# Per-tile selection of the expert's first-layer weights in the MoE tile loop moved from GpSimd to the Vector engine

A Trainium2 kernel in raw Bass, reviewed for correctness before it was run.

## The reference

~~~python
import numpy as np
import jax
import jax.numpy as jnp
def _softmax(x, axis=-1):
    return jax.nn.softmax(x, axis=axis)
def _gelu(x):
    return jax.nn.gelu(x, approximate=True)
def _silu(x):
    return jax.nn.silu(x)
def _sigmoid(x):
    return jax.nn.sigmoid(x)
def _layernorm(x, axis=-1, eps=1e-05):
    m = jnp.mean(x, axis=axis, keepdims=True)
    v = jnp.var(x, axis=axis, keepdims=True)
    return (x - m) / jnp.sqrt(v + eps)
def _scatter_add(tgt, idx, src, axis=0):
    return tgt.at[idx].add(src)
def _segment_sum(src, seg, n):
    return jax.ops.segment_sum(src, seg, n)
kernel_name = 'mk_seq_postln_d2_jaxref_r8_4a9e5d'
def setup_inputs(seed: int=0):
    np.random.seed(seed)
    _w = jnp.asarray
    def _L0_attn_setup():
        import jax, jax.numpy as jnp
        import numpy as np
        import math
        HIDDEN = 128
        key = jax.random.key(seed)
        kx, kq, kk, kv = jax.random.split(key, 4)
        B, S, H = (4, 512, HIDDEN)
        scale = 1.0 / math.sqrt(H)
        x = jax.random.normal(kx, (B, S, H), dtype=jnp.float32)
        Wq = jax.random.normal(kq, (H, H), dtype=jnp.float32) * scale
        Wk = jax.random.normal(kk, (H, H), dtype=jnp.float32) * scale
        Wv = jax.random.normal(kv, (H, H), dtype=jnp.float32) * scale
        return {'x': x, 'Wq': Wq, 'Wk': Wk, 'Wv': Wv}
    _L0_attn_in = _L0_attn_setup()
    def _L0_ffn_setup():
        import jax, jax.numpy as jnp
        import numpy as np
        MIN_EXPERT_CAPACITY = 4
        CAPACITY_FACTOR = 1.0
        def _moe_forward(x, router_w, w1, b1, w2, b2):
            B, S, D = x.shape
            E = router_w.shape[1]
            G = 1
            T = B * S
            C = max(int(round(CAPACITY_FACTOR * T / E)), MIN_EXPERT_CAPACITY)
            xt = x.reshape(G, T, D)
            logits = jnp.einsum('gtd,de->gte', xt, router_w)
            probs = jax.nn.softmax(logits, axis=-1)
            gate = jnp.max(probs, axis=-1)
            idx = jnp.argmax(probs, axis=-1)
            emask = jax.nn.one_hot(idx, E, dtype=x.dtype)
            pos = jnp.cumsum(emask, axis=1) * emask - 1.0
            pos = pos.astype(jnp.int32)
            slot = jax.nn.one_hot(pos, C, dtype=x.dtype)
            dispatch = emask[..., None] * slot
            combine = dispatch * gate[..., None, None]
            expert_inputs = jnp.einsum('gtd,gtec->gecd', xt, dispatch)
            h = jax.nn.relu(jnp.einsum('gecd,edf->gecf', expert_inputs, w1) + b1[None, :, None, :])
            expert_outputs = jnp.einsum('gecf,efd->gecd', h, w2) + b2[None, :, None, :]
            out = jnp.einsum('gecd,gtec->gtd', expert_outputs, combine)
            return out.reshape(B, S, D)
        key = jax.random.key(seed)
        k0, k1, k2, k3 = jax.random.split(key, 4)
        B, S, D, E, F = (4, 256, 128, 8, 512)
        x = jax.random.normal(k0, (B, S, D), dtype=jnp.float32)
        router_w = jax.random.normal(k1, (D, E), dtype=jnp.float32) * D ** (-0.5)
        w1 = jax.random.normal(k2, (E, D, F), dtype=jnp.float32) * D ** (-0.5)
        b1 = jnp.zeros((E, F), dtype=jnp.float32)
        w2 = jax.random.normal(k3, (E, F, D), dtype=jnp.float32) * F ** (-0.5)
        b2 = jnp.zeros((E, D), dtype=jnp.float32)
        return {'x': x, 'router_w': router_w, 'w1': w1, 'b1': b1, 'w2': w2, 'b2': b2}
    _L0_ffn_in = _L0_ffn_setup()
    def _L1_attn_setup():
        import jax, jax.numpy as jnp
        import numpy as np
        B, L, D = (2, 256, 128)
        H, HD = (16, 64)
        LD = 32
        key = jax.random.key(seed)
        ks = jax.random.split(key, 6)
        s = lambda fan_in: 1.0 / np.sqrt(fan_in)
        x_bld = jax.random.normal(ks[0], (B, L, D), dtype=jnp.float32)
        Wq = jax.random.normal(ks[1], (D, H, HD), dtype=jnp.float32) * s(D)
        Wkv_down = jax.random.normal(ks[2], (D, LD), dtype=jnp.float32) * s(D)
        Wk_up = jax.random.normal(ks[3], (LD, H, HD), dtype=jnp.float32) * s(LD)
        Wv_up = jax.random.normal(ks[4], (LD, H, HD), dtype=jnp.float32) * s(LD)
        Wout = jax.random.normal(ks[5], (H, HD, D), dtype=jnp.float32) * s(H * HD)
        return {'x_bld': x_bld, 'Wq': Wq, 'Wkv_down': Wkv_down, 'Wk_up': Wk_up, 'Wv_up': Wv_up, 'Wout': Wout}
    _L1_attn_in = _L1_attn_setup()
    def _L1_ffn_setup():
        import jax, jax.numpy as jnp
        import numpy as np
        B, S, D, H, E = (4, 256, 128, 512, 8)
        key = jax.random.key(seed)
        ks = jax.random.split(key, 8)
        s_d = 1.0 / np.sqrt(D)
        s_h = 1.0 / np.sqrt(H)
        return {'x': jax.random.normal(ks[0], (B, S, D), dtype=jnp.float32), 'gate_w': jax.random.uniform(ks[1], (E, D), jnp.float32, -s_d, s_d), 'gate_b': jax.random.uniform(ks[2], (E,), jnp.float32, -s_d, s_d), 'w1': jax.random.uniform(ks[3], (E, H, D), jnp.float32, -s_d, s_d), 'b1': jax.random.uniform(ks[4], (E, H), jnp.float32, -s_d, s_d), 'w2': jax.random.uniform(ks[5], (E, D, H), jnp.float32, -s_h, s_h), 'b2': jax.random.uniform(ks[6], (E, D), jnp.float32, -s_h, s_h)}
    _L1_ffn_in = _L1_ffn_setup()
    _d = {'L0_attn_x': _L0_attn_in['x'], 'L0_attn_Wq': _L0_attn_in['Wq'], 'L0_attn_Wk': _L0_attn_in['Wk'], 'L0_attn_Wv': _L0_attn_in['Wv'], 'L0_ffn_router_w': _L0_ffn_in['router_w'], 'L0_ffn_w1': _L0_ffn_in['w1'], 'L0_ffn_b1': _L0_ffn_in['b1'], 'L0_ffn_w2': _L0_ffn_in['w2'], 'L0_ffn_b2': _L0_ffn_in['b2'], 'L1_attn_Wq': _L1_attn_in['Wq'], 'L1_attn_Wkv_down': _L1_attn_in['Wkv_down'], 'L1_attn_Wk_up': _L1_attn_in['Wk_up'], 'L1_attn_Wv_up': _L1_attn_in['Wv_up'], 'L1_attn_Wout': _L1_attn_in['Wout'], 'L1_ffn_gate_w': _L1_ffn_in['gate_w'], 'L1_ffn_gate_b': _L1_ffn_in['gate_b'], 'L1_ffn_w1': _L1_ffn_in['w1'], 'L1_ffn_b1': _L1_ffn_in['b1'], 'L1_ffn_w2': _L1_ffn_in['w2'], 'L1_ffn_b2': _L1_ffn_in['b2']}
    _x0 = _d['L0_attn_x']
    _d['L0_attn_x'] = jax.random.normal(jax.random.fold_in(jax.random.key(seed), 1), (2, 1024, 128), dtype=_x0.dtype)
    del _x0
    return _d
def reference(L0_attn_x, L0_attn_Wq, L0_attn_Wk, L0_attn_Wv, L0_ffn_router_w, L0_ffn_w1, L0_ffn_b1, L0_ffn_w2, L0_ffn_b2, L1_attn_Wq, L1_attn_Wkv_down, L1_attn_Wk_up, L1_attn_Wv_up, L1_attn_Wout, L1_ffn_gate_w, L1_ffn_gate_b, L1_ffn_w1, L1_ffn_b1, L1_ffn_w2, L1_ffn_b2):
    def _L0_attn_ref(x, Wq, Wk, Wv):
        import jax, jax.numpy as jnp
        import numpy as np
        import math
        HIDDEN = 128
        B, S, H = x.shape
        q = jnp.einsum('bsh,oh->bso', x, Wq)
        k = jnp.einsum('bsh,oh->bso', x, Wk)
        v = jnp.einsum('bsh,oh->bso', x, Wv)
        scores = jnp.einsum('bqh,bkh->bqk', q, k) / jnp.sqrt(jnp.float32(H))
        causal = jnp.tril(jnp.ones((S, S), dtype=bool))
        scores = jnp.where(causal[None, :, :], scores, -jnp.inf)
        att = jax.nn.softmax(scores, axis=-1)
        return jnp.einsum('bqk,bkh->bqh', att, v)
    def _L0_ffn_ref(x, router_w, w1, b1, w2, b2):
        import jax, jax.numpy as jnp
        import numpy as np
        MIN_EXPERT_CAPACITY = 4
        CAPACITY_FACTOR = 1.0
        def _moe_forward(x, router_w, w1, b1, w2, b2):
            B, S, D = x.shape
            E = router_w.shape[1]
            G = 1
            T = B * S
            C = max(int(round(CAPACITY_FACTOR * T / E)), MIN_EXPERT_CAPACITY)
            xt = x.reshape(G, T, D)
            logits = jnp.einsum('gtd,de->gte', xt, router_w)
            probs = jax.nn.softmax(logits, axis=-1)
            gate = jnp.max(probs, axis=-1)
            idx = jnp.argmax(probs, axis=-1)
            emask = jax.nn.one_hot(idx, E, dtype=x.dtype)
            pos = jnp.cumsum(emask, axis=1) * emask - 1.0
            pos = pos.astype(jnp.int32)
            slot = jax.nn.one_hot(pos, C, dtype=x.dtype)
            dispatch = emask[..., None] * slot
            combine = dispatch * gate[..., None, None]
            expert_inputs = jnp.einsum('gtd,gtec->gecd', xt, dispatch)
            h = jax.nn.relu(jnp.einsum('gecd,edf->gecf', expert_inputs, w1) + b1[None, :, None, :])
            expert_outputs = jnp.einsum('gecf,efd->gecd', h, w2) + b2[None, :, None, :]
            out = jnp.einsum('gecd,gtec->gtd', expert_outputs, combine)
            return out.reshape(B, S, D)
        return _moe_forward(x, router_w, w1, b1, w2, b2)
    def _L1_attn_ref(x_bld, Wq, Wkv_down, Wk_up, Wv_up, Wout):
        import jax, jax.numpy as jnp
        import numpy as np
        B, L, D = (2, 256, 128)
        H, HD = (16, 64)
        LD = 32
        q_blhd = jnp.einsum('bld,dhk->blhk', x_bld, Wq)
        latent_bll = jnp.einsum('bld,dc->blc', x_bld, Wkv_down)
        k_blhd = jnp.einsum('blc,chk->blhk', latent_bll, Wk_up)
        v_blhd = jnp.einsum('blc,chk->blhk', latent_bll, Wv_up)
        attn = jnp.einsum('bqhd,bkhd->bhqk', q_blhd, k_blhd) / jnp.sqrt(jnp.asarray(HD, dtype=x_bld.dtype))
        l = x_bld.shape[1]
        mask = (jnp.arange(l)[None, :] <= jnp.arange(l)[:, None])[None, None]
        neg_inf = jnp.finfo(attn.dtype).min
        attn = jax.nn.softmax(jnp.where(mask, attn, neg_inf), axis=-1)
        y_blhd = jnp.einsum('bhqk,bkhd->bqhd', attn, v_blhd)
        return jnp.einsum('bqhd,hdo->bqo', y_blhd, Wout)
    def _L1_ffn_ref(x, gate_w, gate_b, w1, b1, w2, b2):
        import jax, jax.numpy as jnp
        import numpy as np
        B, S, D, H, E = (4, 256, 128, 512, 8)
        b, s, d = x.shape
        xf = x.reshape(-1, d)
        logits = xf @ gate_w.T + gate_b
        top1 = jnp.argmax(logits, axis=-1)
        out = jnp.zeros_like(xf)
        n_experts = w1.shape[0]
        for e in range(n_experts):
            h = jax.nn.relu(xf @ w1[e].T + b1[e])
            y = h @ w2[e].T + b2[e]
            out = out + jnp.where((top1 == e)[:, None], y, jnp.zeros((), y.dtype))
        return out.reshape(b, s, d)
    x = L0_attn_x
    x = _layernorm(x + _L0_attn_ref(x, L0_attn_Wq, L0_attn_Wk, L0_attn_Wv), axis=-1)
    x = _layernorm(x + _L0_ffn_ref(x, L0_ffn_router_w, L0_ffn_w1, L0_ffn_b1, L0_ffn_w2, L0_ffn_b2), axis=-1)
    x = _layernorm(x + _L1_attn_ref(x, L1_attn_Wq, L1_attn_Wkv_down, L1_attn_Wk_up, L1_attn_Wv_up, L1_attn_Wout), axis=-1)
    x = _layernorm(x + _L1_ffn_ref(x, L1_ffn_gate_w, L1_ffn_gate_b, L1_ffn_w1, L1_ffn_b1, L1_ffn_w2, L1_ffn_b2), axis=-1)
    return x
_drawn_inputs = setup_inputs
def setup_inputs(seed=0):
    import zlib
    import numpy as np
    out = dict(_drawn_inputs(seed))
    spreads = {'L0_ffn_b1': (0.0, 0.1), 'L0_ffn_b2': (0.0, 0.1)}
    factors = {'L1_ffn_b1': 2.847}
    for name, (base, spread) in spreads.items():
        noise = np.random.default_rng([zlib.crc32(name.encode()), seed]).standard_normal(out[name].shape)
        drawn = base * np.exp(spread * noise) if base else spread * noise
        out[name] = jnp.asarray(drawn.astype(out[name].dtype))
    for name, factor in factors.items():
        out[name] = (out[name] * factor).astype(out[name].dtype)
    return out
~~~

## The kernel before

This version passed the check below.

Parts that the change does not touch are left out, as marked.

~~~python
from contextlib import ExitStack
import concourse.bass as bass
from concourse import mybir
ALU = mybir.AluOpType
ACT = mybir.ActivationFunctionType
AX = mybir.AxisListType
F32 = mybir.dt.float32
F16 = mybir.dt.float16
BF16 = mybir.dt.bfloat16
I32 = mybir.dt.int32
P = 128
D = 128
EPS = 1e-5
NEG = -1e38
KB = 4
class Chain:
    def __init__(self, eng, sem):
        self.eng, self.sem, self.n = eng, sem, 0
    def step(self, ins):
        self.n += 1
        ins.then_inc(self.sem, 1)
        self.eng.wait_ge(self.sem, self.n)
def build(nc, x_tok_d, x_t_d, wq0, wk0, wv0_t, router, w1a_d, b1a_d, w2a_d, b2a_d,
          wq1_t, wkv, wku_t, wvu_t, wout, gate_w_t, gate_b, w1b_d, b1b_d, w2b_d, b2b_d,
          const_f_d, const_b_d, out_d):
    T = x_tok_d.shape[0]
    B = 2
    S = T // B
    NT = T // P
    NS = S // P
    E = router.shape[1]
    F = w1a_d.shape[2]
    FC = F // P
    W1 = F + FC
    H, HD, LD = wq1_t.shape[1], wq1_t.shape[0], wkv.shape[1]
    G = H * LD // P
    HG = H // G
    CAP = max(round(T / E), 4)
    TILES = (E * CAP // P, NT + E - 1)
    SCALE0, SCALE1 = float(D) ** -0.5, float(HD) ** -0.5
    ctx = ExitStack()
    with ctx:
        def sb(name, shape, dt=F32):
            return ctx.enter_context(nc.sbuf_tensor(name, shape, dt))
        def sem(name):
            return ctx.enter_context(nc.semaphore(name))
# ... lines 47 to 65 left out
        ones_f = sb("ones_f", [1, P])
        w1 = sb("w1", [P, E, W1])
        w2 = sb("w2", [P, E, FC, D])
        b2 = sb("b2", [1, E, D])
# ... lines 70 to 75 left out
        psum = ctx.enter_context(nc.psum_tensor("psum", [P, 8, 512], F32))
        slots_d = [nc.dram_tensor(f"slots{i}", [TILES[i] * P, D], F32, kind="Internal").ap() for i in range(2)]
        outs_d = [nc.dram_tensor(f"outs{i}", [TILES[i] * P, D], F32, kind="Internal").ap() for i in range(2)]
        q_d = nc.dram_tensor("q_parts", [2, H * LD, T], F16, kind="Internal").ap()
        s_small = sem("small_weights_in")
        s_x = sem("x_in")
        s_w = [sem("experts0_in"), sem("experts1_in")]
        s_heads = sem("head_weights_in")
        s_zero = sem("scratch_zeroed")
        def load_experts(eng, layer):
            w1_d, b1_d, w2_d, b2_d = ((w1a_d, b1a_d, w2a_d, b2a_d), (w1b_d, b1b_d, w2b_d, b2b_d))[layer]
            eng.dma_start(w1[:, :, 0:F], w1_d.rearrange("e d f -> d e f")).then_inc(s_w[layer], 16)
            eng.dma_start(w1[:, :, F:W1], b1_d.rearrange("p (e c) -> p e c", c=FC)).then_inc(s_w[layer], 16)
            for e in range(E):
                eng.dma_start(w2[:, e], w2_d[e].rearrange("(c p) d -> p c d", p=P)).then_inc(s_w[layer], 16)
            eng.dma_start(b2[:], b2_d.rearrange("(o e) d -> o e d", o=1)).then_inc(s_w[layer], 16)
        EXPERT_LOADS = 16 * (3 + E)
        def norm_stats(dve, ch, t):
# ... lines 94 to 100 left out
        def norm_apply(dve, dst, s_rstd, s_norm):
            dve.wait_ge(s_rstd, 1)
            for t in range(NT):
                dve.tensor_scalar(dst[:, t, :], pre[:, t, :], mv[:, t, 0:1], rstd[:, t:t + 1],
                                  ALU.subtract, ALU.mult).then_inc(s_norm, 1)
        def attend0():
            c2 = ExitStack()
            with c2, nc.Block() as block:
                def sb2(name, shape, dt=F32):
                    return c2.enter_context(nc.sbuf_tensor(name, shape, dt))
# ... lines 111 to 130 left out
                def _(sp):
# ... lines 132 to 156 left out
                    sp.wait_ge(s_heads, 64)
                @block.gpsimd
                def _(pool):
                    pool.memset(zeros[:], 0.0).then_inc(s_z, 1)
# ... lines 161 to 163 left out
                def _(pe):
# ... lines 165 to 176 left out
                    def scores(i):
# ... lines 178 to 184 left out
                        for c in range(0, w, 512):
# ... lines 186 to 188 left out
                            pe.matmul(dst, qt[:, i * P:(i + 1) * P], xt[:, b * S + c:b * S + c + k],
                                      start=True, stop=not last)
                        pe.matmul(dst[:, k - P:k], ident_b, mask_qk, start=False, stop=True).then_inc(s_sc, 1)
                    def turn(i):
# ... lines 193 to 248 left out
                def _(dve):
# ... lines 250 to 255 left out
                    def row_max(i):
# ... lines 257 to 260 left out
                        dve.wait_ge(s_m, i + 1)
                        dve.tensor_scalar(nm[:, i:i + 1], m[:, i:i + 1], -SCALE0, None, ALU.mult).then_inc(s_nm, 1)
                    row_max(0)
                    for i in range(NT):
# ... lines 265 to 279 left out
                        ins = dve.scalar_tensor_tensor(pre[:, i, :], psum[:, 6 + i % 2, 0:D], rden[:, i:i + 1],
                                                       x0[:, i, :], ALU.mult, ALU.add)
                        ins.then_inc(s_oc, 1)
                        dve.wait_ge(s_oc, i + 1)
                        norm_stats(dve, ch, i).then_inc(s_stats, 1)
                    norm_apply(dve, xa, s_rstd, s_norm)
        def experts(layer, src, dst):
            tiles = TILES[layer]
            c2 = ExitStack()
            with c2:
                def sb2(name, shape, dt=F32):
                    return c2.enter_context(nc.sbuf_tensor(f"f{layer}_{name}", shape, dt))
                def sm(name):
                    return sem(f"f{layer}_{name}")
                slot = sb2("slot", [P, NT], I32)
                owner = sb2("owner", [1, tiles], I32)
                gate = sb2("gate", [P, NT])
                with ExitStack() as c3, nc.Block() as block:
                    def sb3(name, shape, dt=F32):
                        return c3.enter_context(nc.sbuf_tensor(f"f{layer}_{name}", shape, dt))
# ... lines 300 to 316 left out
                    offs = sb3("offs", [P, E])
                    past = sb3("past", [1, tiles, E])
                    own_f = sb3("own_f", [1, tiles])
                    s_tr, s_trc, s_lg, s_ch, s_pick, s_cnt, s_dif, s_ex, s_slot, s_sc = (sm(n) for n in (
                        "turned", "turned_copied", "logits", "route_chain", "picked", "counted", "dif", "exp",
# ... lines 322 to 356 left out
                    def _(dve):
# ... lines 358 to 363 left out
                        ch.step(dve.tensor_tensor(hit[:], lg[:], wide(top[:]), ALU.is_equal))
                        ch.step(dve.tensor_tensor(cand[:], hit[:], rank, ALU.mult))
                        ch.step(dve.tensor_reduce(best[:], cand[:], AX.X, ALU.max))
                        ch.step(dve.tensor_tensor(pick[:], rank, wide(best[:]), ALU.is_equal))
# ... lines 368 to 373 left out
                        dve.wait_ge(s_cnt, 1)
                        counted = psum[:, 5, 0:NT * E].rearrange("p (t e) -> p t e", e=E)
                        if layer == 0:
                            ch.step(dve.tensor_tensor(cnt[:], counted, pick[:], ALU.mult))
                            ch.step(dve.tensor_reduce(count[:], cnt[:], AX.X, ALU.add))
                            ch.step(dve.tensor_scalar(place[:], best[:], -float(CAP), float(CAP * E - 1),
                                                      ALU.mult, ALU.add))
                            ch.step(dve.tensor_tensor(place[:], place[:], count[:], ALU.add))
                            ch.step(dve.tensor_scalar(over[:], count[:], float(CAP), float(CAP * E), ALU.is_gt, ALU.mult))
                            ch.step(dve.tensor_tensor(place[:], place[:], over[:], ALU.add))
                        else:
                            dve.wait_ge(s_cnt, 2)
                            ch.step(dve.tensor_copy(tot[:], psum[:, 6, 0:E]))
                            ch.step(dve.tensor_tensor(more[:], tot[:].unsqueeze(2).broadcast_to((P, E, NT)), edge,
                                                      ALU.is_gt))
                            ch.step(dve.tensor_reduce(used[:], more[:], AX.X, ALU.add))
                            ch.step(dve.tensor_copy(ends[:, 0, :], used[:]))
                            k, at = 1, 0
                            while k < E:
                                ch.step(dve.tensor_copy(ends[:, 1 - at, 0:k], ends[:, at, 0:k]))
                                ch.step(dve.tensor_tensor(ends[:, 1 - at, k:E], ends[:, at, k:E], ends[:, at, 0:E - k],
                                                          ALU.add))
                                k, at = 2 * k, 1 - at
                            ch.step(dve.tensor_tensor(offs[:], ends[:, at, :], used[:], ALU.subtract))
                            ch.step(dve.tensor_scalar(offs[:], offs[:], float(P), -1.0, ALU.mult, ALU.add))
                            ch.step(dve.tensor_tensor(cnt[:], counted, offs[:].unsqueeze(1).broadcast_to((P, NT, E)),
                                                      ALU.add))
                            ch.step(dve.tensor_tensor(cnt[:], cnt[:], pick[:], ALU.mult))
                            ch.step(dve.tensor_reduce(place[:], cnt[:], AX.X, ALU.add))
                            ch.step(dve.tensor_tensor(past[:], ends[0:1, at, :].unsqueeze(1).broadcast_to((1, tiles, E)),
                                                      tile_no[0:1, 0:tiles, :], ALU.is_le))
                            ch.step(dve.tensor_reduce(own_f[:], past[:], AX.X, ALU.add))
                            ch.step(dve.tensor_scalar(own_f[:], own_f[:], float(E - 1), None, ALU.min))
                            ch.step(dve.tensor_copy(owner[:], own_f[:]))
                        dve.tensor_copy(slot[:], place[:]).then_inc(s_slot, 1)
                    @block.gpsimd
                    def _(pool):
                        pool.wait_ge(s_slot, 1)
                        for t in range(NT):
                            pool.indirect_dma_start(
                                slots_d[layer], bass.IndirectOffsetOnAxis(ap=slot[:, t:t + 1], axis=0),
                                src[:, t, :], None, bounds_check=tiles * P - 1, oob_is_err=False).then_inc(s_sc, 16)
                        pool.wait_ge(s_sc, 16 * NT)
                with ExitStack() as c3, nc.Block() as block:
                    def sb3(name, shape, dt=F32):
                        return c3.enter_context(nc.sbuf_tensor(f"f{layer}_{name}", shape, dt))
                    rows = sb3("rows", [P, 2, D])
                    rows_t = sb3("rows_t", [P, 2, P])
                    w1_now = sb3("w1_now", [P, 2, W1])
                    hid = sb3("hid", [P, 2, FC, P])
                    ybuf = sb3("ybuf", [P, 2, D])
                    s_in = [sm("rows_in_a"), sm("rows_in_b")]
                    s_out = [sm("out_stored_a"), sm("out_stored_b")]
                    s_tr, s_trc, s_w1, s_h, s_ra, s_rb, s_y, s_yc = (sm(n) for n in (
                        "row_turned", "row_copied", "w1_chosen", "hidden", "relu_act", "relu_dve", "out", "out_copied"))
                    loops = (tiles - 3) // 2
                    begin, end = 2, 2 + 2 * ((tiles - 4) // 2)
                    def expert_of(eng, t, k=None, off=0):
                        if layer == 0:
                            return t * P // CAP if k is None else k + (off * P) // CAP
                        if k is None:
                            return eng.value_load(owner[0:1, t:t + 1], min_val=0, max_val=E - 1)
                        return eng.value_load(owner[0:1, bass.ds(2 * k + off, 1)], min_val=0, max_val=E - 1)
                    def over_tiles(eng, body, start, stop):
                        lo = start + 4 + start % 2
                        hi = lo + 2 * ((stop - 2 - lo) // 2)
                        for t in range(start, lo):
                            body(t, t % 2, None, 0)
                        with eng.Fori(lo // 2, hi // 2) as k:
                            body(2 * k, 0, k, 0)
                            body(2 * k + 1, 1, k, 1)
                        for t in range(hi, stop):
                            body(t, t % 2, None, 0)
                    @block.sync
                    def _(sp):
                        def load(t, par, k, off):
                            if k is not None or t >= 2:
                                sp.wait_ge(s_tr, t - 1)
                            sp.dma_start(rows[:, par, :], slots_d[layer][bass.ds(t * P, P), :]).then_inc(s_in[par], 16)
                        over_tiles(sp, load, 0, tiles)
                    @block.gpsimd
                    def _(pool):
                        def choose(t, par, k, off):
                            if k is not None or t >= 2:
                                pool.wait_ge(s_ra, t - 1)
                                pool.wait_ge(s_rb, t - 1)
                            e = expert_of(pool, t, k, off)
                            pool.wait_ge(s_w[layer], EXPERT_LOADS)
                            pool.tensor_copy(w1_now[:, par:par + 1, :], w1[:, bass.ds(e, 1), :]).then_inc(s_w1, 1)
                        over_tiles(pool, choose, 0, tiles)
                    @block.tensor
                    def _(pe):
                        pe.wait_ge(s_w[layer], EXPERT_LOADS)
                        def turn(t, par, k, off):
                            pe.wait_ge(s_in[par], 16 * (k + (off // 2) + 1) if k is not None else 16 * (t // 2 + 1))
                            if k is not None or t >= 2:
                                pe.wait_ge(s_trc, t - 1)
                            pe.transpose(psum[:, par, 0:P], rows[:, par, :], ident).then_inc(s_tr, 1)
                        def hidden(t, par, k, off):
                            pe.wait_ge(s_trc, t + 1)
                            pe.wait_ge(s_w1, t + 1)
                            if k is not None or t >= 2:
                                pe.wait_ge(s_ra, t - 1)
                                pe.wait_ge(s_rb, t - 1)
                            for c in range(FC):
                                mm = pe.matmul(psum[:, 2 + 2 * par + c % 2, (c // 2) * P:(c // 2 + 1) * P],
                                               w1_now[:, par, c * P:(c + 1) * P], rows_t[:, par, :],
                                               start=True, stop=True)
                            mm.then_inc(s_h, 1)
                        def out(t, par, k, off):
                            e = expert_of(pe, t, k, off)
                            pe.wait_ge(s_ra, t + 1)
                            pe.wait_ge(s_rb, t + 1)
                            if k is not None or t >= 2:
                                pe.wait_ge(s_yc, t - 1)
                            dst_y = psum[:, 6 + par, 0:D]
                            for c in range(FC):
                                pe.matmul(dst_y, hid[:, par, c, :], w2[:, bass.ds(e, 1), c, :],
                                          start=(c == 0), stop=False)
                            mm = pe.matmul(dst_y, ones_f[:], b2[0:1, bass.ds(e, 1), :], start=False, stop=True)
                            mm.then_inc(s_y, 1)
                        turn(0, 0, None, 0)
                        turn(1, 1, None, 0)
                        hidden(0, 0, None, 0)
                        def step(t, par, k, off):
                            turn(t + 2, par, k, off + 2)
                            hidden(t + 1, 1 - par, k, off + 1)
                            out(t, par, k, off)
                        over_tiles(pe, step, 0, tiles - 2)
                        hidden(tiles - 1, (tiles - 1) % 2, None, 0)
                        out(tiles - 2, tiles % 2, None, 0)
                        out(tiles - 1, (tiles - 1) % 2, None, 0)
                    @block.scalar
                    def _(act):
                        def copy_rows(t, par, k, off):
                            act.wait_ge(s_tr, t + 1)
                            if k is not None or t >= 2:
                                act.wait_ge(s_h, t - 1)
                            nc.scalar.copy(rows_t[:, par, :], psum[:, par, 0:P]).then_inc(s_trc, 1)
                        def relu(t, par, k, off):
                            act.wait_ge(s_h, t + 1)
                            if k is not None or t >= 2:
                                act.wait_ge(s_y, t - 1)
                            for c in (0, 2):
                                ins = nc.scalar.activation(hid[:, par, c, :],
                                                           psum[:, 2 + 2 * par, (c // 2) * P:(c // 2 + 1) * P],
                                                           ACT.Relu, bias=w1_now[:, par, F + c:F + c + 1])
                            ins.then_inc(s_ra, 1)
                        def store(t, par, k, off):
                            act.wait_ge(s_y, t + 1)
                            if k is not None or t >= 2:
                                n = t // 2 if k is None else k + off // 2
                                act.wait_ge(s_out[par], 16 * n)
                            nc.scalar.copy(ybuf[:, par, :], psum[:, 6 + par, 0:D]).then_inc(s_yc, 1)
                            act.wait_ge(s_yc, t + 1)
                            act.dma_start(outs_d[layer][bass.ds(t * P, P), :], ybuf[:, par, :]).then_inc(s_out[par], 16)
                        copy_rows(0, 0, None, 0)
                        copy_rows(1, 1, None, 0)
                        relu(0, 0, None, 0)
                        def step(t, par, k, off):
                            copy_rows(t + 2, par, k, off + 2)
                            relu(t + 1, 1 - par, k, off + 1)
                            store(t, par, k, off)
                        over_tiles(act, step, 0, tiles - 2)
                        relu(tiles - 1, (tiles - 1) % 2, None, 0)
                        store(tiles - 2, tiles % 2, None, 0)
                        store(tiles - 1, (tiles - 1) % 2, None, 0)
                        act.wait_ge(s_out[0], 16 * ((tiles + 1) // 2))
                        act.wait_ge(s_out[1], 16 * (tiles // 2))
                    @block.vector
                    def _(dve):
                        def relu(t, par, k, off):
                            dve.wait_ge(s_h, t + 1)
                            if k is not None or t >= 2:
                                dve.wait_ge(s_y, t - 1)
                            for c in (1, 3):
                                ins = dve.tensor_scalar(hid[:, par, c, :],
                                                        psum[:, 3 + 2 * par, (c // 2) * P:(c // 2 + 1) * P],
                                                        w1_now[:, par, F + c:F + c + 1], 0.0, ALU.add, ALU.max)
                            ins.then_inc(s_rb, 1)
                        over_tiles(dve, relu, 0, tiles)
                with nc.Block() as block:
                    s_g0, s_g, s_ch, s_stats, s_var, s_rstd, s_norm, s_fin = (sm(n) for n in (
                        "cleared", "gathered", "sum_chain", "stats", "var", "rstd", "normed", "stored"))
                    s_gat = [sm(f"gathered{c}") for c in range(NT // KB)]
                    @block.gpsimd
                    def _(pool):
                        if layer == 0:
                            pool.memset(got[:], 0.0).then_inc(s_g0, 1)
                            pool.wait_ge(s_g0, 1)
                        for t in range(NT):
                            pool.indirect_dma_start(
                                got[:, t, :], None, outs_d[layer],
                                bass.IndirectOffsetOnAxis(ap=slot[:, t:t + 1], axis=0),
                                bounds_check=tiles * P - 1, oob_is_err=False).then_inc(s_gat[t // KB], 16)
                        norm_rstd(pool, s_stats, s_var, s_rstd)
                    @block.vector
                    def _(dve):
                        ch = Chain(dve, s_ch)
                        for t in range(NT):
                            if t % KB == 0:
                                dve.wait_ge(s_gat[t // KB], 16 * KB)
                            if layer == 0:
                                ch.step(dve.scalar_tensor_tensor(pre[:, t, :], got[:, t, :], gate[:, t:t + 1],
                                                                 src[:, t, :], ALU.mult, ALU.add))
                            else:
                                ch.step(dve.tensor_tensor(pre[:, t, :], got[:, t, :], src[:, t, :], ALU.add))
                            norm_stats(dve, ch, t).then_inc(s_stats, 1)
                        norm_apply(dve, dst, s_rstd, s_norm)
                    if layer == 1:
                        @block.sync
                        def _(sp):
                            for c in range(NT // KB):
                                sp.wait_ge(s_norm, (c + 1) * KB)
                                sp.dma_start(out_d.rearrange("(t p) d -> p t d", p=P)[:, c * KB:(c + 1) * KB, :],
                                             dst[:, c * KB:(c + 1) * KB, :]).then_inc(s_fin, 16)
                            sp.wait_ge(s_fin, 16 * NT // KB)
        def attend1(src, dst):
            c2 = ExitStack()
            with c2:
                def sb2(name, shape, dt=F32):
                    return c2.enter_context(nc.sbuf_tensor("a1_" + name, shape, dt))
                def sm(name):
                    return sem("a1_" + name)
                lat = sb2("lat", [P, T], F16)
                latv = sb2("latv", [P, NT, LD + 2])
                y_all = sb2("y_all", [P, NT, H * LD])
                Y1 = LD + 1
                with ExitStack() as c3, nc.Block() as block:
                    qh = c3.enter_context(nc.sbuf_tensor("a1_qh", [P, 2, T], F16))
                    ql = c3.enter_context(nc.sbuf_tensor("a1_ql", [P, 2, T], F16))
                    s_tr, s_trc, s_p, s_ph, s_pl, s_v, s_vc, s_one = (sm(n) for n in (
                        "turned", "turned_copied", "projected", "high", "low", "latv", "latv_copied", "ones"))
                    s_st = [sm("q_stored_a"), sm("q_stored_b")]
                    CH = T // 512
                    @block.tensor
                    def _(pe):
                        for c in range(NT // KB):
                            for t in range(c * KB, (c + 1) * KB):
                                mm = pe.transpose(psum[:, c, (t % KB) * P:(t % KB + 1) * P], src[:, t, :], ident)
                            mm.then_inc(s_tr, 1)
                        for n in range((G + 1) * CH):
                            g, c = divmod(n, CH)
                            if g == 0:
                                pe.wait_ge(s_trc, c + 1)
                            if n >= 4:
                                pe.wait_ge(s_pl, n - 3)
                            w = wkv_s[:].rearrange("p r c -> p (r c)") if g == 0 else wqk[:, (g - 1) * P:g * P]
                            pe.matmul(psum[:, 4 + n % 4, :], w, xt[:, c * 512:(c + 1) * 512],
                                      start=True, stop=True).then_inc(s_p, 1)
                        for t in range(NT):
                            mm = pe.matmul(psum[:, 0, t * LD:(t + 1) * LD], xt[:, t * P:(t + 1) * P], wkv_s[:, 0, :],
                                           start=True, stop=True)
                        mm.then_inc(s_v, 1)
                    @block.scalar
                    def _(act):
                        for c in range(NT // KB):
                            act.wait_ge(s_tr, c + 1)
                            nc.scalar.copy(xt[:, c * 512:(c + 1) * 512], psum[:, c, :]).then_inc(s_trc, 1)
                        for n in range((G + 1) * CH):
                            g, c = divmod(n, CH)
# ... lines 635 to 643 left out
                    def _(dve):
                        for n in range((G + 1) * CH):
# ... lines 646 to 654 left out
                            else:
                                if g >= 3 and c == 0:
                                    dve.wait_ge(s_st[(g - 1) % 2], 32)
                                dve.tensor_tensor(ql[:, (g - 1) % 2, cols], psum[:, 4 + n % 4, :],
                                                  qh[:, (g - 1) % 2, cols], ALU.subtract).then_inc(s_pl, 1)
                    @block.gpsimd
                    def _(pool):
                        pool.memset(latv[:, :, LD:LD + 2], 1.0).then_inc(s_one, 1)
# ... lines 663 to 672 left out
                with ExitStack() as c3, nc.Block() as block:
                    def sb3(name, shape, dt=F32):
                        return c3.enter_context(nc.sbuf_tensor("a1_" + name, shape, dt))
                    UN = 4
# ... lines 677 to 679 left out
                    NE = 4
# ... lines 681 to 686 left out
                    NP = len(pieces)
                    groups = [(0,)] + [(j, NS - j) for j in range(1, NS // 2)] + [(NS // 2,)]
                    NG = len(groups)
                    def over_units(eng, body):
                        U = H * B
# ... lines 692 to 701 left out
                    def _(sp):
                        def load(u, w, h, last):
                            if not early(u, UN):
                                sp.wait_ge(s_sc, NG * (u - UN + 1))
                            b = w % B
                            for r in range(4):
                                sp.dma_start(q[r * LD:(r + 1) * LD, w, :],
                                             q_d[r // 2][bass.ds(h * LD, LD), b * S:(b + 1) * S]).then_inc(s_q[w], 16)
                        over_units(sp, load)
                    @block.tensor
                    def _(pe):
                        def max_piece(u, w, k, n):
                            i, c, wd = pieces[n]
                            if n == 0:
                                pe.wait_ge(s_q[w], 64 * (k + 1))
                            if not (early(u, 1) and n < 2):
                                pe.wait_ge(s_mt, NP * u + n - 1)
                            b = w % B
                            done = c + wd == (i + 1) * P
                            dst_s = psum[:, n % 2, 0:wd]
                            mm = pe.matmul(dst_s, q[:, w, i * P:(i + 1) * P], lat[:, b * S + c:b * S + c + wd],
                                           start=True, stop=not done)
                            if done:
                                mm = pe.matmul(dst_s[:, wd - P:wd], ident_b, mask_qk, start=False, stop=True)
                            mm.then_inc(s_ms, 1)
                        def score(u, w, g):
                            b = w % B
                            if g == 0:
                                pe.wait_ge(s_dg, u + 1)
                            if not (early(u, 1) and g < 2):
                                pe.wait_ge(s_ex, NG * u + g - 1)
                            at = 0
                            for j in groups[g]:
                                lo, end_q = j * P, S
                                while lo < end_q:
# ... lines 737 to 741 left out
                                    mm = pe.matmul(dst_s, ones_b,
                                                   diag[:, w % 2, lo // P:(lo + k) // P, :].rearrange("p a n -> p (a n)"),
                                                   start=False, stop=not diagonal)
                                    if diagonal:
                                        mm = pe.matmul(dst_s[:, 0:P], ident_b, mask_kq, start=False, stop=True)
                                    lo, at = lo + k, at + k
                            mm.then_inc(s_sc, 1)
                        def weigh(u, w, g):
                            b = w % B
                            pe.wait_ge(s_ex, NG * u + g + 1)
                            if g == 0 and not early(u, 2):
                                pe.wait_ge(s_y, u - 1)
                            at = 0
# ... lines 755 to 763 left out
                        def unit(u, w, h, last):
# ... lines 765 to 768 left out
                            for g in range(NG):
                                if not last:
                                    for _ in range(share[g]):
                                        w1n = (w + 1) % UN
                                        kk = (u // UN if k is not None else loop_k[0]) + (1 if w1n == 0 else 0)
                                        max_piece(u + 1, w1n, kk, n)
                                        n += 1
# ... lines 776 to 779 left out
                        U = H * B
# ... lines 781 to 789 left out
                    def _(act):
                        def unit(u, w, h, last):
                            for g in range(NG):
                                wd = sum(S - j * P for j in groups[g])
                                n = NG * w + g
                                act.wait_ge(s_sc, NG * u + g + 1)
                                if not (early(u, 1) and g < NE):
                                    act.wait_ge(s_pv, NG * u + g - NE + 1)
                                nc.scalar.activation(
# ... lines 799 to 803 left out
                    def _(dve):
                        def maxima(u, w):
                            for n, (i, c, wd) in enumerate(pieces):
                                dve.wait_ge(s_ms, NP * u + n + 1)
                                if n == 0 and not early(u, 2):
                                    dve.wait_ge(s_dg, u - 1)
                                dve.tensor_reduce(nmax[:, w % 2, i + NS * (c // 512):i + NS * (c // 512) + 1],
# ... lines 811 to 816 left out
                        def unit(u, w, h, last):
                            if not last:
                                maxima(u + 1, (w + 1) % UN)
                            b = w % B
# ... lines 821 to 823 left out
                            dve.wait_ge(s_rd, u + 1)
                            dve.tensor_tensor(y_all[:, b * NS:(b + 1) * NS, bass.ds(h * LD, LD)], outs[:, :, 0:LD],
                                              rden[:, w % 2, :].unsqueeze(2).broadcast_to((P, NS, LD)),
                                              ALU.mult).then_inc(s_y, 1)
                        over_units(dve, unit)
                    @block.gpsimd
                    def _(pool):
                        def unit(u, w, h, last):
                            pool.wait_ge(s_nm, u + 1)
                            if not early(u, 2):
                                pool.wait_ge(s_sc, NG * (u - 1))
                            pool.tensor_tensor(diag[:, w % 2], ident_b.unsqueeze(1).broadcast_to((P, NS, P)),
                                               nmax[:, w % 2, 0:NS].unsqueeze(2).broadcast_to((P, NS, P)),
                                               ALU.mult).then_inc(s_dg, 1)
                        over_units(pool, unit)
                with ExitStack() as c3, nc.Block() as block:
                    yt = c3.enter_context(nc.sbuf_tensor("a1_yt", [P, 2, G, P], F32))
# ... lines 841 to 870 left out
                    def _(dve):
# ... lines 872 to 878 left out
                        norm_apply(dve, dst, s_rstd, s_norm)
                    @block.gpsimd
                    def _(pool):
                        norm_rstd(pool, s_stats, s_var, s_rstd)
# ... lines 883 to 886 left out
def constants(T, E, tiles):
    import numpy as np
    import ml_dtypes
    NT = T // P
    f = np.zeros((P, 4 * P + NT * E + E * NT + 32), np.float32)
    f[:, 0:P] = np.eye(P)
    f[:, P:P + NT * E] = np.tile(E - np.arange(E), NT)
    f[:, 2 * P:2 * P + E * NT] = np.tile(P * np.arange(NT), E)
    f[:, 3 * P:3 * P + tiles * E] = np.repeat(np.arange(tiles), E)
    f[:, 3 * P + tiles * E:3 * P + tiles * E + NT] = -0.5
    i = np.arange(P)
    b = np.concatenate([np.eye(P), np.ones((P, P)), (i[:, None] <= i[None, :]),
# ... lines 899 to 901 left out
def kernel(**inputs):
# ... lines 903 to 908 left out
    E = a["L0_ffn_router_w"].shape[1]
# ... lines 910 to 929 left out
    args = [nc.dram_tensor(k, v.shape, mybir.dt.from_np(v.dtype), kind="ExternalInput").ap() for k, v in arrays.items()]
    out = nc.dram_tensor("out_dram", (B * S, Dm), F32, kind="ExternalOutput").ap()
# ... lines 932 to 935 left out
~~~

## The change

Each 128-row tile needs its expert's W1 block and bias columns copied into the two-slot buffer `w1_now`. The copy used to run on GpSimd; it now runs on the Vector engine as an exact fp32 multiply by 1.0, which is the faster engine for streaming elementwise work. The Vector stream is software-pipelined like the PE and ACT streams: two weight blocks are chosen ahead, and `choose(t + 2)` is issued before `relu(t + 1)`. The wait on the Vector engine's own relu counter is dropped because that relu now precedes the copy in the same queue.

~~~diff
--- before.py
+++ after.py
@@ -450,18 +450,8 @@
                             if k is not None or t >= 2:
                                 sp.wait_ge(s_tr, t - 1)
                             sp.dma_start(rows[:, par, :], slots_d[layer][bass.ds(t * P, P), :]).then_inc(s_in[par], 16)
                         over_tiles(sp, load, 0, tiles)
-                    @block.gpsimd
-                    def _(pool):
-                        def choose(t, par, k, off):
-                            if k is not None or t >= 2:
-                                pool.wait_ge(s_ra, t - 1)
-                                pool.wait_ge(s_rb, t - 1)
-                            e = expert_of(pool, t, k, off)
-                            pool.wait_ge(s_w[layer], EXPERT_LOADS)
-                            pool.tensor_copy(w1_now[:, par:par + 1, :], w1[:, bass.ds(e, 1), :]).then_inc(s_w1, 1)
-                        over_tiles(pool, choose, 0, tiles)
                     @block.tensor
                     def _(pe):
                         pe.wait_ge(s_w[layer], EXPERT_LOADS)
                         def turn(t, par, k, off):
@@ -550,9 +540,23 @@
                                 ins = dve.tensor_scalar(hid[:, par, c, :],
                                                         psum[:, 3 + 2 * par, (c // 2) * P:(c // 2 + 1) * P],
                                                         w1_now[:, par, F + c:F + c + 1], 0.0, ALU.add, ALU.max)
                             ins.then_inc(s_rb, 1)
-                        over_tiles(dve, relu, 0, tiles)
+                        def choose(t, par, k, off):
+                            e = expert_of(dve, t, k, off)
+                            if k is not None or t >= 2:
+                                dve.wait_ge(s_ra, t - 1)
+                            dve.tensor_scalar(w1_now[:, par:par + 1, :], w1[:, bass.ds(e, 1), :], 1.0, None,
+                                              ALU.mult).then_inc(s_w1, 1)
+                        dve.wait_ge(s_w[layer], EXPERT_LOADS)
+                        choose(0, 0, None, 0)
+                        choose(1, 1, None, 0)
+                        relu(0, 0, None, 0)
+                        def step(t, par, k, off):
+                            choose(t + 2, par, k, off + 2)
+                            relu(t + 1, 1 - par, k, off + 1)
+                        over_tiles(dve, step, 0, tiles - 2)
+                        relu(tiles - 1, (tiles - 1) % 2, None, 0)
                 with nc.Block() as block:
                     s_g0, s_g, s_ch, s_stats, s_var, s_rstd, s_norm, s_fin = (sm(n) for n in (
                         "cleared", "gathered", "sum_chain", "stats", "var", "rstd", "normed", "stored"))
                     s_gat = [sm(f"gathered{c}") for c in range(NT // KB)]
~~~

## The check

The check is the build for the chip, then a run in the instruction-level simulator with its race detector on. The run must end, and the outputs must be finite and agree with the reference within bounds. The ways it can end:

A. it passes
B. a data race: two accesses to the same memory (SBUF, PSUM or DRAM) that nothing orders, a PSUM bank conflict among them
C. a semaphore race: a wait that different increments can meet, or an increment or clear that is not ordered with a wait and can change what the wait sees
D. deadlock or hang: instructions wait on each other for ever, whether the build finds the cycle, the simulator stops, or the run times out
E. NaN or inf turns up in an output or on the way
F. wrong values: finite, but they differ from the reference by more than the check allows
G. a read of memory that was never written or still holds another tile's data, or an access out of bounds
H. the build refuses the kernel: no space, an operand or instruction that the hardware rules do not allow, or a check of the builder such as low-precision accumulation
I. the chip stops the program with an error

## The review, before the run

Sizes: T=2048, E=8, CAP=256, W1=516. There are 16 tiles in layer 0 and 23 in layer 1.

**Reuse of `w1_now[par]`.** `choose(t+2)` overwrites the slot of tile t, which has three readers.
- ACT `relu(t)` reads the bias. `dve.wait_ge(s_ra, t - 1)`, with t+2 put in, asks for s_ra ≥ t+1, which is the end of that relu.
- PE `hidden(t)` reads the weights. ACT's relu waited for `s_h` ≥ t+1, so the same wait covers PE transitively. The old Pool code used the same path.
- DVE `relu(t)` reads `w1_now[:, par, F + c:F + c + 1]` as a pointer scalar. The old wait on `s_rb` is gone, so only program order separates this read from the copy behind it.

The third reader deserves the least trust. It is a write after a read on one engine. The Trainium skill (VectorE: DVE Perf Modes) says that DVE's drain does not make a same-engine read-after-write safe, but this hazard runs the other way. The skill gives DVE a strict FIFO queue, so the earlier instruction takes its scalar before the later one writes. The code already relies on in-order completion: only the second of the two relu instructions carries `s_rb`, and PE reads both halves of `hid` after it. The remaining risk is a race detector that wants a semaphore even for this pair.

**Read after write.** DVE `relu(t)` reads biases that DVE `choose(t)` wrote. It first waits for `s_h` ≥ t+1, and `hidden(t)` waited for `s_w1` ≥ t+1, so a semaphore chain runs DVE → PE → DVE. ACT's bias read has the same cover. The two copies into one slot, `choose(t)` and `choose(t+2)`, are ordered through s_w1, s_h and s_ra.

**Counts.** `choose` runs for 0, 1 and then 2..tiles-1, which is `tiles` increments of `s_w1`. `relu` runs for 0, then 1..tiles-2, then tiles-1, which is `tiles` increments of `s_rb`. Each semaphore has one incrementing engine.

**Deadlock.** DVE order is c0 c1 r0 c2 r1 c3 and so on.
- c(t+2) needs ACT relu(t), which needs hidden(t) and out(t-2).
- hidden(t) needs c(t) and both relus of t-2. out(t-2) needs the same relus.
- ACT's preceding copy_rows(t+1) needs turn(t+1), which PE issues before hidden(t).

Everything required sits earlier in the DVE queue, so no cycle appears. At the start, c0 and c1 wait only for the expert loads.

**Indices.**
- Layer 0 dynamic: off is 2 or 3, so `k + (off * P) // CAP` is k+1, equal to (2k+off)//2. The loop has lo=4 and hi=12, so k is 2..5 and e is 3..6.
- Layer 1 dynamic: lo=4 and hi=18, so k is 2..8 and `2 * k + off` is at most 19, below 23.
- The static tail uses t+2 up to tiles-1. Parity is kept, since t+2 has the parity of t.

**Operands.**
- Both sides are [128, 1, 516] fp32, and the product with 1.0 is exact.
- `value_load` and register-offset slices already run on PE. DVE already uses `bass.ds(h * LD, LD)` in attend1.
- `value_load` occurs about as often as in PE's `out`.
- `owner` was written in the previous block under `ch.step`.

**Loads.** `dve.wait_ge(s_w[layer], EXPERT_LOADS)` precedes the first read of `w1`: 16·11 = 176, matching the eleven DMAs. The load calls themselves are not shown. This block issues none of them, so reuse of `w1` by layer 1 should still be separated by the block boundary, as PE's reads of `w2` are.

**PSUM.** The waits guarding bank reuse are unchanged. `hidden` itself still waits for both `s_ra` and `s_rb`, and DVE still reads banks 3 and 5 while ACT reads 2 and 4.

**Uninitialised reads.** `hidden(t)` cannot start before `choose(t)` has filled all 516 columns.

Chances: A 71%, B 16%, C 2%, D 3%, E 1%, F 2%, G 1%, H 4%, I 0%.

Forecast: A.

## The result

The version failed with a data race.

~~~text
RaceCondition: Single-core race (core 0)
WRITE(f0_w1_now) without proper synchronization with prior op READ(f0_w1_now) which is DVE instruction #161, but this WRITE is only synchronized with DVE instructions through #159.
Prior Instruction I-1425 : DVE TensorScalarPtr wait:S[f0_hidden]>=1 out=[dt.float32@f0_hid_set+128:[[1024, 128], [1, 128]]] in=[dt.float32@psum_set+1536:[[4096, 128], [1, 128]], dt.float32@f0_w1_now_set+513:[[1032, 128], [1, 1]], 0] op0=AluOpType.add reverse0=False op1=AluOpType.max reverse1=False apply_transpose=False is_tensor_scalar_addr=False is_scalar_tensor_tensor=False is_tensor_tensor_scan=False negate_second_output=False 
Current Instruction I-1428 : DVE TensorScalarPtr wait:S[f0_relu_act]>=1 out=[dt.float32@f0_w1_now_set:[[1032, 128], [1, 516]]] in=[dt.float32@w1_set+516:[[4128, 128], [1, 516]], 1] op0=AluOpType.mult reverse0=False op1=AluOpType.bypass reverse1=False apply_transpose=False is_tensor_scalar_addr=False is_scalar_tensor_tensor=False is_tensor_tensor_scan=False negate_second_output=False  update:S[f0_w1_chosen]++1
~~~

## The repair

A later version passed the same check. Against the failing version:

~~~diff
--- before.py
+++ after.py
@@ -539,18 +539,19 @@
                             for c in (1, 3):
                                 ins = dve.tensor_scalar(hid[:, par, c, :],
                                                         psum[:, 3 + 2 * par, (c // 2) * P:(c // 2 + 1) * P],
                                                         w1_now[:, par, F + c:F + c + 1], 0.0, ALU.add, ALU.max)
                             ins.then_inc(s_rb, 1)
                         def choose(t, par, k, off):
                             e = expert_of(dve, t, k, off)
                             if k is not None or t >= 2:
                                 dve.wait_ge(s_ra, t - 1)
+                                dve.wait_ge(s_rb, t - 1)
                             dve.tensor_scalar(w1_now[:, par:par + 1, :], w1[:, bass.ds(e, 1), :], 1.0, None,
                                               ALU.mult).then_inc(s_w1, 1)
                         dve.wait_ge(s_w[layer], EXPERT_LOADS)
                         choose(0, 0, None, 0)
                         choose(1, 1, None, 0)
                         relu(0, 0, None, 0)
                         def step(t, par, k, off):
                             choose(t + 2, par, k, off + 2)
                             relu(t + 1, 1 - par, k, off + 1)
~~~

## Why

**The two instructions.** The tool names two Vector instructions in layer 0. The prior one reads `f0_w1_now_set+513`, which is `F + c` with F = 512 and c = 1 in slot 0. It takes `psum_set+1536`, the start of bank 3, and waits for `f0_hidden` at 1. That is the c = 1 half of `relu(0)`.

The current one writes all 516 columns of slot 0 from `w1_set+516`. An offset of 516 is expert 1, and layer 0 gives `t * P // CAP` = 2·128 // 256 = 1 for t = 2. It waits for `f0_relu_act` at 1, which is `dve.wait_ge(s_ra, t - 1)` with t = 2. So it is `choose(2)`, called from the first `step` with t = 0.

**What orders them.** The queue order is `choose(0)`, `choose(1)`, `relu(0)`, `choose(2)`. `choose(2)` overwrites the bias columns that `relu(0)` reads through `w1_now[:, par, F + c:F + c + 1]`. Its only wait in that trip is on `s_ra`.

That wait is met by ACT's `relu(0)`, which waited for `s_h` ≥ 1. PE's `hidden(0)` raised `s_h` after waiting for `s_w1` ≥ 1, which `choose(0)` raised. The chain therefore reaches back to `choose(0)` on the Vector engine and no further. DVE `relu(0)` also starts on `s_h` ≥ 1, beside ACT's relu, and nothing on the chain waits for it.

This fits "only synchronized with DVE instructions through #159" against a read at #161. If only the two copies and the relu halves are numbered here, `choose(0)` is #159, `choose(1)` is #160 and the c = 1 half is #161. The message does not say which instructions #159 and #160 are, so that numbering is an inference.

**Where it came from.** On GpSimd the copy had `pool.wait_ge(s_rb, t - 1)`, which covered the Vector engine's bias reads. The move dropped it and left queue order alone to do its work. In this run the detector did not accept queue order on the Vector engine as ordering a write behind an earlier read.

The c = 3 half, which reads column 515, stands in the same relation to the write. The report names only the c = 1 half.

**The repair.** The only line added is `dve.wait_ge(s_rb, t - 1)` in `choose`. For t = 2 it asks for `s_rb` ≥ 1. `ins.then_inc(s_rb, 1)` sits on the c = 3 half of `relu(0)`, the later of the two. A wait on it synchronises the write with Vector instructions through that half, and so with the c = 1 half before it.

In general `choose(t + 2)` waits for `s_rb` ≥ t + 1, which is `relu(t)`. That relu is already ahead of it in the Vector queue, either as `relu(0)` before the loop or from the preceding `step`. The wait can always be met and adds no cycle.

In the model that the check applies, this cures the fault, since the read is now complete before the write may start. The repaired version passed the same check, so the rest of the change, including the `tensor_scalar` by 1.0 and the new pipelining, stands.

**Not settled.** The failing run stopped at the first pair. Later trips and layer 1 had the same missing wait, but no message for them is shown. The run does not show that any value would have been wrong.

## On a chip

Nothing shown settles whether this does harm on a chip. The Trainium skill (VectorE: DVE Perf Modes) measures stale same-engine reads after writes and says that an instruction which is not held may start before the pipe empties, but it measures no write overtaking an earlier scalar read. If the write did overtake, the Vector engine's `relu(0)` could add expert 1's bias to a tile of expert 0.

## The review in hindsight

The review picked out the right pair and the dropped `s_rb` wait, called it the place of least trust, and gave B 16%. It then set the doubt largely aside with "The skill gives DVE a strict FIFO queue, so the earlier instruction takes its scalar before the later one writes." FIFO is an order of issue. The step took it to order the earlier read before the later write as well, which nothing shown settles for the chip. The review did name "a race detector that wants a semaphore even for this pair" as the remaining risk, and that is what the run showed.

The supporting argument describes the code correctly but does not carry over: "The code already relies on in-order completion: only the second of the two relu instructions carries `s_rb`". There a semaphore on the later instruction covers a prefix of the Vector stream, and a reader waits on it. `relu(0)` raises `s_rb` as well, but `choose(2)` does not wait on it.

The code gave the sign before any run. The deleted block held `pool.wait_ge(s_rb, t - 1)`, and the new one put nothing in its place. Tracing `s_ra` ≥ 1 back through `s_h` and `s_w1` ends at `choose(0)`, short of `relu(0)`. The Vector code in routing also passes most of its printed operations to `Chain`, which waits on its own semaphore after each of them. Three of the review's other conclusions, on counts, deadlock and indices, agree with the pass of the repaired version.

## What to carry to other kernels

When work moves onto the engine that also reads the buffer, keep the wait on that engine's own counter, after checking that the increment it asks for is issued earlier in the same queue; in this check, queue order on the Vector engine did not order a write behind an earlier read. For each overwrite, trace its waits back to the last instruction on every reading engine, its own included, and see whether the chain reaches the read. Here the check accepted one increment on the later of the two reads, once the copy waited for it.
